# A change to a kernel

A Trainium2 kernel in raw Bass. Each change is traced through the code before it is run; then its result is given, and at the end why.

## The inputs

From the reference program:

~~~python
kernel_name = 'mk_conv_preact_d1_conv_nhwc768_9e1717'
_drawn_inputs = setup_inputs
def setup_inputs(seed: int = 0):
    np.random.seed(seed)
    _w = jnp.asarray
    def _rec_inputs():
        import jax
        import jax.numpy as jnp
        _gk = jax.random.key(seed)
        x = -0.0001538 + 1 * jax.random.normal(jax.random.fold_in(_gk, 1), (8, 32, 32, 768), jnp.float32)
        return x
    x = _rec_inputs()
    def _L0_conv_setup():
        import jax, jax.numpy as jnp
        import numpy as np
        B, Hs, Ws, DIM = (8, 32, 32, 768)
        NH, HD = (12, 64)
        def get_rel_pos(size, rel_pos):
            coords = jnp.arange(size)[:, None] - jnp.arange(size)[None, :] + (size - 1)
            return rel_pos[coords]
        key = jax.random.key(seed)
        ks = jax.random.split(key, 7)
        inv = 1.0 / np.sqrt(DIM)
        return {'x': jax.random.normal(ks[0], (B, Hs, Ws, DIM), jnp.float32), 'qkv_w': jax.random.normal(ks[1], (3 * DIM, DIM), jnp.float32) * inv, 'qkv_b': jax.random.normal(ks[2], (3 * DIM,), jnp.float32) * 0.02, 'proj_w': jax.random.normal(ks[3], (DIM, DIM), jnp.float32) * inv, 'proj_b': jax.random.normal(ks[4], (DIM,), jnp.float32) * 0.02, 'rel_pos_h': jax.random.normal(ks[5], (2 * Hs - 1, HD), jnp.float32) * 0.02, 'rel_pos_w': jax.random.normal(ks[6], (2 * Ws - 1, HD), jnp.float32) * 0.02}
    _L0_conv_all = _L0_conv_setup()
    _L0_conv_in = {k: v for k, v in _L0_conv_all.items() if k in ('qkv_w', 'qkv_b', 'proj_w', 'proj_b', 'rel_pos_h', 'rel_pos_w', )}
    del _L0_conv_all
    return {
        "x": x,
        "L0_conv_qkv_w": _L0_conv_in["qkv_w"],
        "L0_conv_qkv_b": _L0_conv_in["qkv_b"],
        "L0_conv_proj_w": _L0_conv_in["proj_w"],
        "L0_conv_proj_b": _L0_conv_in["proj_b"],
        "L0_conv_rel_pos_h": _L0_conv_in["rel_pos_h"],
        "L0_conv_rel_pos_w": _L0_conv_in["rel_pos_w"],
    }
def setup_inputs(seed=0):
    import zlib
    import numpy as np
    out = dict(_drawn_inputs(seed))
    spreads = {}
    factors = {'L0_conv_qkv_b': 2.739,
     'L0_conv_proj_b': 2.841,
     'L0_conv_rel_pos_h': 3.294,
     'L0_conv_rel_pos_w': 2.838}
    for name, (base, spread) in spreads.items():
        noise = np.random.default_rng([zlib.crc32(name.encode()), seed]).standard_normal(out[name].shape)
        drawn = base * np.exp(spread * noise) if base else spread * noise
        out[name] = jnp.asarray(drawn.astype(out[name].dtype))
    for name, factor in factors.items():
        out[name] = (out[name] * factor).astype(out[name].dtype)
    return out
~~~

## The kernel

This version passes the check below. Parts that the changes do not touch are left out, as marked.

~~~python
from contextlib import ExitStack
import numpy as np
import concourse.bass as bass
from concourse import mybir
F32 = mybir.dt.float32
F32R = mybir.dt.float32r
ACT = mybir.ActivationFunctionType
ALU = mybir.AluOpType
AX_X = mybir.AxisListType.X
P = 128
B, HS, WS, C = 8, 32, 32, 768
T = HS * WS
HALF = T // 2
NH, D = 12, 64
NPAIR = NH // 2
NIT = B * NPAIR
CB = C // P
KB = T // P
NREL = 2 * HS - 1
GROUP = C // 32
PER_GROUP = GROUP // CB
EPS = 1e-5
SCALE = float(D) ** -0.5
def positive(value):
    return not isinstance(value, int) or value > 0
def words(ap):
    return ap.bitcast(F32)
def project_qkv(nc, x_t, w_t, bias_cols, group_mean, qk_hi, qk_lo, v_rows):
    QK = 2 * CB
    VN = C // 2
    VG = 2 * (HALF // P)
    NG = QK + VG
    BANKS, SLOTS = 5, 4
    with ExitStack() as ctx:
        sb = lambda name, shape, dt: ctx.enter_context(nc.sbuf_tensor(name, shape, dt))
        sem = lambda name: ctx.enter_context(nc.semaphore(name))
# ... lines 37 to 54 left out
        ps = ctx.enter_context(nc.psum_tensor("ps_qkv", [P, BANKS, HALF], F32))
        ps_stat = ctx.enter_context(nc.psum_tensor("ps_stat", [P, HALF], F32))
# ... lines 57 to 119 left out
            def deviation(i):
                act.wait_ge(var_ready, i + 1)
                nc.scalar.activation(std[:, :], gvar[:, :], ACT.Sqrt).then_inc(std_ready, 1)
            def split_hi(n, h):
                act.wait_ge(x_normed, n + 1)
                nc.scalar.activation(x_hi[:, h], x_raw[:, :, h * HALF:(h + 1) * HALF], ACT.Identity).then_inc(x_hi_done, 1)
# ... lines 126 to 153 left out
        def _(dve):
# ... lines 155 to 164 left out
            STEPS = 2 * CB + 6
# ... lines 166 to 189 left out
            def normalise(n, h, i):
                dve.wait_ge(dve_step, 1 + (i + 1) * STEPS)
                if positive((n - 1) * NG):
                    dve.wait_ge(group_done, (n - 1) * NG)
                xh = x_raw[:, :, h * HALF:(h + 1) * HALF]
                nc.vector.tensor_scalar(xh, xh, gmean[:, 0:1], rstd[:, 1:2], ALU.subtract, ALU.mult).then_inc(x_normed, 1)
                dve.wait_ge(x_hi_done, n + 1)
                nc.vector.tensor_tensor(x_lo[:, h], xh, words(x_hi[:, h]), ALU.subtract).then_inc(x_lo_done, 1)
            def image(i, last):
                normalise(2 * i + 1, 1, i)
                for h in range(2):
# ... lines 201 to 203 left out
                    for g in range(QK):
# ... lines 205 to 210 left out
                        nc.vector.scalar_tensor_tensor(out_lo[:, s, :], ps[:, g % BANKS, :], bias[:, g:g + 1],
                                                       words(out_hi[:, s, :]), ALU.add, ALU.subtract).then_inc(lo_out, 1)
                    if h == 0 and not last:
                        reciprocal_deviation(i + 1)
# ... lines 215 to 223 left out
        def _(pe):
            def group_average(done, ready, col, i):
                pe.wait_ge(ready, i + 1)
                nc.tensor.matmul(ps_stat[:, 0:2], mean4[:, :], col, start=True, stop=True).then_inc(done, 1)
            def image(i, last):
                for h in range(2):
                    n = 2 * i + h
                    pe.wait_ge(x_lo_done, n + 1)
                    for g in range(NG):
                        if BANKS <= g < BANKS + QK:
                            pe.wait_ge(lo_out, n * QK + g - BANKS + 1)
                        else:
                            before = g - BANKS - QK if g >= BANKS else g - BANKS
                            pe.wait_ge(v_out, VG + n * VG + before + 1)
                        if g < QK:
                            out = ps[:, g % BANKS, :]
# ... lines 240 to 267 left out
def attend(nc, qk_hi, qk_lo, v_pairs, rel_tables, one_hots, identity, rel_scratch, den_scratch, rec_scratch, o_pairs):
    q_hi_d, k_hi_d = qk_hi
    q_lo_d, k_lo_d = qk_lo
    SLOTS = 4
    with ExitStack() as ctx:
        sb = lambda name, shape, dt: ctx.enter_context(nc.sbuf_tensor(name, shape, dt))
        pb = lambda name, shape: ctx.enter_context(nc.psum_tensor(name, shape, F32))
        sem = lambda name: ctx.enter_context(nc.semaphore(name))
        two = lambda name, shape, dt: [sb(f"{name}{i}", shape, dt) for i in range(2)]
        q_hi = two("q_hi", [P, 2, T], F32R)
        q_lo = two("q_lo", [P, 2, T], F32R)
        q_max = two("q_max", [P, 2, T], F32R)
        k_hi = two("k_hi", [P, 2, T], F32R)
        k_lo = two("k_lo", [P, 2, T], F32R)
# ... lines 282 to 287 left out
        rel = sb("rel", [P, T], F32)
        prob = sb("prob", [P, 2, SLOTS, T], F32)
# ... lines 290 to 301 left out
        ps_s = pb("ps_s", [P, 2, T])
        ps_o = pb("ps_o", [P, T])
        aux = pb("aux", [P, T])
        own = [slice(0, D), slice(D, P)]
        h_rows = [slice(D, D + HS), slice(0, HS)]
        w_rows = [slice(D + HS, P), slice(HS, D)]
        max_row = [slice(D, D + 1), slice(0, 1)]
        consts_in, consts_out, memsets, table_lo = sem("consts_in"), sem("consts_out"), sem("memsets"), sem("table_lo")
        qp_in, heads_in, offs_stored, rel_in, max_rows_in, o_stored = (
            sem(n) for n in ("qp_in", "heads_in", "offs_stored", "rel_in", "max_rows_in", "o_stored"))
        den_stored, den_in, rec_stored, rec_in = (sem(n) for n in ("den_stored", "den_in", "rec_stored", "rec_in"))
        offs_done, offs_out = sem("offs_done"), sem("offs_out")
        q_copied, rel_hi_done, rel_lo_done = sem("q_copied"), sem("rel_hi_done"), sem("rel_lo_done")
        tile_done, max_done, max_ready, max_t_ps, max_t_done = (
            sem(n) for n in ("tile_done", "max_done", "max_ready", "max_t_ps", "max_t_done"))
        s_done, exp_done, pv_done = sem("s_done"), sem("exp_done"), sem("pv_done")
        sums = [sem("sum0"), sem("sum1")]
        den_done, den_out, rec_small, raw_out, o_done = (
            sem(n) for n in ("den_done", "den_out", "rec_small", "raw_out", "o_done"))
        block = ctx.enter_context(nc.Block())
        SCORES = 2 * KB
        TILES = 2 * 2 * KB
        PER_STEP = (0, 0, 5, 5, 5, 5, 6, 6)
        FIRST_TILE = [sum(PER_STEP[:kb]) for kb in range(KB)]
        MEMSETS = 7
        CONSTS_OUT = 9
        def pairs(engine, pair):
            for n in range(3):
                pair(n, n % 2)
            with engine.Fori(1, NIT // 2 - 2) as j:
                pair(2 * j + 1, 1)
                pair(2 * j + 2, 0)
            for n in range(NIT - 3, NIT):
                pair(n, n % 2)
        def before(n, end):
            return not isinstance(n, int) or n < end
        @block.sync
        def _(sp):
            sp.wait_ge(memsets, 1)
            for a, table in enumerate(rel_tables):
                for e in range(2):
                    sp.dma_start(offs[own[e], 0, a * P + e * D:a * P + e * D + NREL], table).then_inc(consts_in, 16)
            for e in range(2):
                sp.dma_start(rel[own[e], :], one_hots).then_inc(consts_in, 16)
            sp.dma_start(ident[:, :], identity).then_inc(consts_in, 16)
            def load_qp(n):
                sp.dma_start(words(qp_hi[:, :]), q_hi_d[n]).then_inc(qp_in, 16)
                sp.dma_start(words(qp_lo[:, :]), q_lo_d[n]).then_inc(qp_in, 16)
            def load_heads(n, s):
                for dst, src in ((q_hi, q_hi_d), (k_hi, k_hi_d), (q_lo, q_lo_d), (k_lo, k_lo_d)):
                    for e in range(2):
                        sp.dma_start(words(dst[s][own[e], e, :]), src[n][own[e], :]).then_inc(heads_in, 16)
                sp.dma_start(v[s][:, :, :], v_pairs[n]).then_inc(heads_in, 16)
            def store_offs(n, s):
                sp.wait_ge(offs_out, 4 * (n + 1))
                for a in range(2):
                    sp.dma_start(rel_scratch[s, a], offs[:, a, :]).then_inc(offs_stored, 16)
            def load_rel(n, s):
                sp.wait_ge(offs_stored, 32 * (n + 1))
                for a, rows in enumerate((h_rows, w_rows)):
                    for e in range(2):
                        src = bass.AP(rel_scratch.tensor, ((2 * s + a) * P + e * D) * T, [[T, HS], [T + WS, HS], [1, WS]])
                        sp.dma_start(rel[rows[e], :].rearrange("p (a b) -> p a b", b=WS), src).then_inc(rel_in, 16)
            def load_max_rows(n, s):
                sp.wait_ge(max_t_done, n + 1)
                for e in range(2):
                    dst = words(q_max[s][max_row[e], e, :]).rearrange("p (a b) -> p a b", b=P)
                    sp.dma_start(dst, words(mx_t[e * KB:(e + 1) * KB, :])).then_inc(max_rows_in, 16)
            def reshape_denominators(n):
                sp.wait_ge(den_out, n + 1)
                sp.dma_start(den_scratch, den[0:P:D, :]).then_inc(den_stored, 16)
                sp.wait_ge(den_stored, 16 * (n + 1))
                sp.dma_start(den_cols[:, :], den_scratch.rearrange("e (p j) -> (e p) j", j=2 * T // P)).then_inc(den_in, 16)
                sp.wait_ge(rec_small, n + 1)
                sp.dma_start(rec_scratch.rearrange("e (p j) -> (e p) j", j=2 * T // P), rec_cols[:, :]).then_inc(rec_stored, 16)
                if positive(n):
                    sp.wait_ge(o_done, n)
                sp.wait_ge(rec_stored, 16 * (n + 1))
                for e in range(2):
                    src = bass.AP(rec_scratch.tensor, e * T, [[0, D], [1, T]])
                    sp.dma_start(rec[own[e], :], src).then_inc(rec_in, 16)
            def store_o(n):
                sp.wait_ge(o_done, n + 1)
                sp.dma_start(o_pairs[n], o[:, :]).then_inc(o_stored, 16)
            load_qp(0)
            sp.wait_ge(memsets, MEMSETS)
            load_heads(0, 0)
            store_offs(0, 0)
            load_qp(1)
            sp.wait_ge(consts_out, CONSTS_OUT)
            load_rel(0, 0)
            store_offs(1, 1)
            load_qp(2)
            sp.wait_ge(rel_lo_done, 4)
            load_rel(1, 1)
            load_max_rows(0, 0)
            def pair(n, s):
                if before(n, NIT - 2):
                    store_offs(n + 2, s)
                if before(n, NIT - 1):
                    if positive(KB * n):
                        sp.wait_ge(pv_done, KB * n)
                    load_heads(n + 1, 1 - s)
                if before(n, NIT - 2):
                    sp.wait_ge(rel_lo_done, 4 * (n + 2))
                if before(n, NIT - 3):
                    load_qp(n + 3)
                if before(n, NIT - 2):
                    load_rel(n + 2, s)
                if positive(n):
                    reshape_denominators(n - 1)
                    store_o(n - 1)
                if before(n, NIT - 1):
                    load_max_rows(n + 1, 1 - s)
            pairs(sp, pair)
            reshape_denominators(NIT - 1)
            store_o(NIT - 1)
            sp.wait_ge(o_stored, 16 * NIT)
        @block.gpsimd
        def _(pool):
            nc.gpsimd.memset(offs[:, 0, 0:2 * P], 0.0).then_inc(memsets, 1)
            nc.gpsimd.memset(ones[:, :], 1.0).then_inc(memsets, 1)
            for s in range(2):
                nc.gpsimd.memset(words(k_lo[s][:, :, :]), 0.0).then_inc(memsets, 1)
                nc.gpsimd.memset(words(q_max[s][:, :, :]), 0.0).then_inc(memsets, 1)
            nc.gpsimd.memset(mx[:, :], 0.0).then_inc(memsets, 1)
            def pair(n, s):
                for kb in range(1, KB):
                    pool.wait_ge(exp_done, SCORES * n + 2 * kb + 1)
                    if kb == 1:
                        if positive(n):
                            pool.wait_ge(den_done, n)
                        nc.gpsimd.tensor_tensor(prob_sum[:, 0, :], prob[:, 0, 0, :], prob[:, 0, 1, :], ALU.add).then_inc(sums[0], 1)
                    else:
                        pool.wait_ge(sums[0], (KB - 1) * n + kb - 1)
                        nc.gpsimd.tensor_tensor(prob_sum[:, 0, :], prob_sum[:, 0, :], prob[:, 0, kb % SLOTS, :],
                                                ALU.add).then_inc(sums[0], 1)
            pairs(pool, pair)
        @block.scalar
        def _(act):
            act.wait_ge(consts_in, 16 * 7)
            nc.scalar.activation(rel_hi[:, :, :], offs[:, 0, 0:2 * P], ACT.Identity).then_inc(consts_out, 1)
            for s in range(2):
                for e in range(2):
                    nc.scalar.activation(k_hi[s][own[1 - e], e, :], rel[own[1 - e], :], ACT.Identity).then_inc(consts_out, 1)
            act.wait_ge(memsets, MEMSETS)
            for s in range(2):
                for e in range(2):
                    nc.scalar.activation(k_lo[s][max_row[e], e, :], rel[max_row[e], :], ACT.Identity,
                                         scale=0.0, bias=1.0).then_inc(consts_out, 1)
            act.wait_ge(table_lo, 1)
            def copy_offs(n):
                for c in range(4):
                    act.wait_ge(offs_done, 4 * n + c + 1)
                    if c == 0 and positive(n):
                        act.wait_ge(offs_stored, 32 * n)
                    nc.scalar.activation(offs[:, c // 2, (c % 2) * HALF:(c % 2 + 1) * HALF],
                                         aux[:, (c % 2) * HALF:(c % 2 + 1) * HALF], ACT.Identity).then_inc(offs_out, 1)
            def rel_high(n, s, e):
                if e == 0:
                    act.wait_ge(rel_in, 64 * (n + 1))
                nc.scalar.activation(q_hi[s][h_rows[e], e, :], rel[h_rows[e], :], ACT.Identity).then_inc(rel_hi_done, 1)
                nc.scalar.activation(q_hi[s][w_rows[e], e, :].rearrange("p (h w) -> p h w", w=WS),
                                     rel[w_rows[e], :].rearrange("p (w h) -> p h w", h=HS), ACT.Identity).then_inc(rel_hi_done, 1)
            def copy_q(n, s):
                act.wait_ge(heads_in, 16 * 9 * (n + 1))
                for e in range(2):
                    nc.scalar.activation(q_max[s][own[e], e, :], words(q_hi[s][own[e], e, :]), ACT.Identity).then_inc(q_copied, 1)
            def copy_output(n):
                act.wait_ge(pv_done, KB * (n + 1))
                if positive(n):
                    act.wait_ge(o_done, n)
                nc.scalar.activation(raw[:, :], ps_o[:, :], ACT.Identity).then_inc(raw_out, 1)
            def copy_denominators(n):
                act.wait_ge(den_done, n + 1)
                if positive(n):
                    act.wait_ge(den_stored, 16 * n)
                nc.scalar.activation(den[:, :], aux[:, :], ACT.Identity).then_inc(den_out, 1)
            copy_offs(0)
            copy_offs(1)
            rel_high(0, 0, 0)
            rel_high(0, 0, 1)
            copy_q(0, 0)
            def pair(n, s):
                if before(n, NIT - 2):
                    copy_offs(n + 2)
                for kb in range(KB):
                    for e in range(2):
                        act.wait_ge(s_done, SCORES * n + 2 * kb + e + 1)
                        if positive(KB * n + kb - SLOTS + 1):
                            act.wait_ge(pv_done, KB * n + kb - SLOTS + 1)
                            summed = max(kb - SLOTS, 1) if kb >= SLOTS else kb - SLOTS + 1
                            act.wait_ge(sums[e], (KB - 1) * n + summed)
                        nc.scalar.activation(prob[:, e, kb % SLOTS, :], ps_s[:, e, :], ACT.Exp).then_inc(exp_done, 1)
                    if kb < 2 and before(n, NIT - 1):
                        rel_high(n + 1, 1 - s, kb)
                    if kb == 0 and positive(n):
                        copy_output(n - 1)
                    if kb == 1 and positive(n):
                        copy_denominators(n - 1)
                    if kb == 2 and before(n, NIT - 1):
                        copy_q(n + 1, 1 - s)
            pairs(act, pair)
            copy_output(NIT - 1)
            copy_denominators(NIT - 1)
        @block.vector
        def _(dve):
            dve.wait_ge(consts_out, 1)
            nc.vector.tensor_tensor(rel_lo[:, :, :].rearrange("p a b -> p (a b)"), offs[:, 0, 0:2 * P],
                                    words(rel_hi[:, :, :]).rearrange("p a b -> p (a b)"), ALU.subtract).then_inc(table_lo, 1)
            dve.wait_ge(memsets, MEMSETS)
            def rel_low(n, s, e):
                dve.wait_ge(rel_hi_done, 4 * n + 2 * e + 2)
                nc.vector.tensor_tensor(q_lo[s][h_rows[e], e, :], rel[h_rows[e], :], words(q_hi[s][h_rows[e], e, :]),
                                        ALU.subtract).then_inc(rel_lo_done, 1)
                q_lo_w, q_hi_w = (x[s][w_rows[e], e, :].rearrange("p (h w) -> p h w", w=WS) for x in (q_lo, q_hi))
                nc.vector.tensor_tensor(q_lo_w, rel[w_rows[e], :].rearrange("p (w h) -> p h w", h=HS), words(q_hi_w),
                                        ALU.subtract).then_inc(rel_lo_done, 1)
            def row_max(n, t):
                dve.wait_ge(tile_done, TILES * n + t + 1)
                if t == 0 and positive(n):
                    dve.wait_ge(max_ready, n)
                nc.vector.reduce_max(half_max[:, t:t + 1], aux[:, (t % 2) * HALF:(t % 2 + 1) * HALF], AX_X).then_inc(max_done, 1)
            def negate_max(n):
                dve.wait_ge(max_done, TILES * (n + 1))
                if positive(n):
                    dve.wait_ge(max_t_ps, n)
                nc.vector.reduce_max(mx[:, 0:2 * KB], half_max[:, :].rearrange("p (t h) -> p t h", h=2), AX_X).then_inc(max_ready, 1)
                dve.wait_ge(max_t_ps, n + 1)
                if positive(n):
                    dve.wait_ge(max_rows_in, 32 * n)
                nc.vector.tensor_scalar(mx_t[:, :], aux[0:2 * KB, 0:P], -1.0, None, ALU.mult).then_inc(max_t_done, 1)
            def add(n, kb):
                dve.wait_ge(exp_done, SCORES * n + 2 * kb + 2)
                if kb == 1:
                    if positive(n):
                        dve.wait_ge(den_done, n)
                    nc.vector.tensor_tensor(prob_sum[:, 1, :], prob[:, 1, 0, :], prob[:, 1, 1, :], ALU.add).then_inc(sums[1], 1)
                else:
                    dve.wait_ge(sums[1], (KB - 1) * n + kb - 1)
                    nc.vector.tensor_tensor(prob_sum[:, 1, :], prob_sum[:, 1, :], prob[:, 1, kb % SLOTS, :],
                                            ALU.add).then_inc(sums[1], 1)
            def invert_denominators(n):
                dve.wait_ge(den_in, 16 * (n + 1))
                if positive(n):
                    dve.wait_ge(rec_stored, 16 * n)
                nc.vector.reciprocal(rec_cols[:, :], den_cols[:, :]).then_inc(rec_small, 1)
            def normalise(n):
                dve.wait_ge(rec_in, 32 * (n + 1))
                dve.wait_ge(raw_out, n + 1)
                if positive(n):
                    dve.wait_ge(o_stored, 16 * n)
                nc.vector.tensor_tensor(o[:, :], raw[:, :], rec[:, :], ALU.mult).then_inc(o_done, 1)
            rel_low(0, 0, 0)
            rel_low(0, 0, 1)
            for t in range(TILES):
                row_max(0, t)
            negate_max(0)
            def pair(n, s):
                for kb in range(KB):
                    if kb >= 2:
                        add(n, kb - 1)
                    elif kb == 0 and positive(n):
                        add(n - 1, KB - 1)
                    if kb < 2 and before(n, NIT - 1):
                        rel_low(n + 1, 1 - s, kb)
                    if before(n, NIT - 1):
                        for t in range(FIRST_TILE[kb], FIRST_TILE[kb] + PER_STEP[kb]):
                            row_max(n + 1, t)
                    if kb == 3 and positive(n):
                        invert_denominators(n - 1)
                    if kb == 6 and positive(n):
                        normalise(n - 1)
                if before(n, NIT - 1):
                    negate_max(n + 1)
# ... lines 577 to 579 left out
            normalise(NIT - 1)
        @block.tensor
        def _(pe):
            def offsets(n):
                pe.wait_ge(qp_in, 32 * (n + 1))
                for c in range(4):
                    a, half = c // 2, c % 2
                    if c < 2:
                        if positive(n - 1):
                            pe.wait_ge(max_t_done, n - 1)
                        elif isinstance(n, int) and n == 1:
                            pe.wait_ge(offs_out, 4)
                    else:
                        pe.wait_ge(offs_out, 4 * n + c - 1)
                    for j, (table, q) in enumerate(((rel_hi, qp_hi), (rel_hi, qp_lo), (rel_lo, qp_hi))):
                        if a == 0:
                            moving = q[:, half * HALF:(half + 1) * HALF]
                        else:
                            moving = q[:, :].rearrange("p (h w) -> p w h", w=WS)[:, half * WS // 2:(half + 1) * WS // 2, :]
                        mm = nc.tensor.matmul(aux[:, half * HALF:(half + 1) * HALF], table[:, a, :], moving,
                                              start=(j == 0), stop=(j == 2))
                    mm.then_inc(offs_done, 1)
            def max_tile(n, s, t):
                e, qb, half = t // (2 * KB), t // 2 % KB, t % 2
                if t == 0:
                    if before(n, NIT - 1):
                        pe.wait_ge(offs_out, 4 * (n + 2))
                    if positive(n - 1):
                        pe.wait_ge(den_out, n - 1)
                    pe.wait_ge(heads_in, 16 * 9 * (n + 1))
                if t >= 2:
                    pe.wait_ge(max_done, TILES * n + t - 1)
                if t % (2 * KB) == 0:
                    pe.wait_ge(rel_hi_done, 4 * n + 2 * e + 2)
                mm = nc.tensor.matmul(aux[:, half * HALF:(half + 1) * HALF], q_hi[s][:, e, qb * P:(qb + 1) * P],
                                      k_hi[s][:, e, half * HALF:(half + 1) * HALF], start=True, stop=True)
                mm.then_inc(tile_done, 1)
            def transpose_max(n):
                pe.wait_ge(max_ready, n + 1)
                nc.tensor.transpose(aux[:, 0:P], mx[:, :], ident[:, :]).then_inc(max_t_ps, 1)
            def scores(n, s, e, kb):
                keys = slice(kb * P, (kb + 1) * P)
                if kb == 0 and e == 0:
                    pe.wait_ge(heads_in, 16 * 9 * (n + 1))
                    pe.wait_ge(rel_lo_done, 4 * (n + 1))
                    pe.wait_ge(q_copied, 2 * (n + 1))
                if positive(SCORES * n + 2 * (kb - 1) + e + 1):
                    pe.wait_ge(exp_done, SCORES * n + 2 * (kb - 1) + e + 1)
                for j, (k, q) in enumerate(((k_hi, q_hi), (k_hi, q_lo), (k_lo, q_max))):
                    if j == 2 and kb == 0 and e == 0:
                        pe.wait_ge(max_rows_in, 32 * (n + 1))
                    for half in range(2):
                        cols = slice(half * HALF, (half + 1) * HALF)
                        mm = nc.tensor.matmul(ps_s[:, e, cols], k[s][:, e, keys], q[s][:, e, cols],
                                              start=(j == 0), stop=(j == 2))
                mm.then_inc(s_done, 1)
            def values(n, s, kb, half):
                if half == 0:
                    pe.wait_ge(exp_done, SCORES * n + 2 * kb + 2)
                for e in range(2):
                    cols = slice(half * HALF, (half + 1) * HALF)
                    mm = nc.tensor.matmul(ps_o[own[e], cols], v[s][:, kb, own[e]], prob[:, e, kb % SLOTS, cols],
                                          start=(kb == 0), stop=(kb == KB - 1))
                if half == 1:
                    mm.then_inc(pv_done, 1)
            def denominators(n):
                if before(n, NIT - 3):
                    pe.wait_ge(offs_out, 4 * (n + 4))
                if before(n, NIT - 1):
                    pe.wait_ge(max_t_done, n + 2)
                for e in range(2):
                    pe.wait_ge(sums[e], (KB - 1) * (n + 1))
                for half in range(2):
                    for e in range(2):
                        cols = slice(half * HALF, (half + 1) * HALF)
                        mm = nc.tensor.matmul(aux[own[e], cols], ones[:, :], prob_sum[:, e, cols], start=True, stop=True)
                mm.then_inc(den_done, 1)
            pe.wait_ge(memsets, MEMSETS)
            pe.wait_ge(consts_out, CONSTS_OUT)
            pe.wait_ge(table_lo, 1)
            offsets(0)
            offsets(1)
            for t in range(TILES):
                max_tile(0, 0, t)
            transpose_max(0)
            def pair(n, s):
                if before(n, NIT - 2):
                    offsets(n + 2)
                for kb in range(KB):
                    t, tiles = FIRST_TILE[kb], PER_STEP[kb] if before(n, NIT - 1) else 0
                    scores(n, s, 0, kb)
                    for i in range(tiles - tiles // 3 - 2):
                        max_tile(n + 1, 1 - s, t + i)
                    t += max(tiles - tiles // 3 - 2, 0)
                    scores(n, s, 1, kb)
                    for i in range(tiles // 3):
                        max_tile(n + 1, 1 - s, t + i)
                    t += tiles // 3
                    if kb == 1 and positive(n):
                        denominators(n - 1)
                        pe.wait_ge(raw_out, n)
                    if kb >= 1 or positive(n):
                        m, ms, mkb = (n, s, kb - 1) if kb else (n - 1, 1 - s, KB - 1)
                        values(m, ms, mkb, 0)
                        if tiles:
                            max_tile(n + 1, 1 - s, t)
                        values(m, ms, mkb, 1)
                        if tiles:
                            max_tile(n + 1, 1 - s, t + 1)
                if before(n, NIT - 1):
                    transpose_max(n + 1)
            pairs(pe, pair)
            values(NIT - 1, 1, KB - 1, 0)
            values(NIT - 1, 1, KB - 1, 1)
            denominators(NIT - 1)
def project_out(nc, x_t, o_pairs, w_t, v_bias_cols, bias_cols, out_t):
    with ExitStack() as ctx:
        sb = lambda name, shape, dt: ctx.enter_context(nc.sbuf_tensor(name, shape, dt))
        sem = lambda name: ctx.enter_context(nc.semaphore(name))
# ... lines 699 to 708 left out
        ps = ctx.enter_context(nc.psum_tensor("ps_y", [P, CB, HALF], F32))
# ... lines 710 to 717 left out
        def _(sp):
            sp.dma_start(v_bias[:, :], v_bias_cols).then_inc(bias_in, 16)
            sp.dma_start(bias[:, :], bias_cols).then_inc(bias_in, 16)
            sp.dma_start(w_raw[:, :, :], w_t.rearrange("(k p) n -> p k n", p=P)).then_inc(w_in, 16)
            def load(i, h):
                cols = slice(h * HALF, (h + 1) * HALF)
                sp.dma_start(o_raw[:, h], o_pairs[i].rearrange("j p t -> p j t")[:, :, cols]).then_inc(o_in[h], 16)
                sp.dma_start(x_res[:, h], x_t[i].rearrange("(k p) t -> p k t", p=P)[:, :, cols]).then_inc(x_in[h], 16)
            load(0, 0)
            load(0, 1)
            def image(i, last):
                for h in range(2):
                    n = 2 * i + h
                    for g in range(CB):
                        sp.wait_ge(y_done, n * CB + g + 1)
                        sp.dma_start(out_t[i, g * P:(g + 1) * P, h * HALF:(h + 1) * HALF], y[:, g, :]).then_inc(y_stored[g], 16)
                    if not last:
                        sp.wait_ge(o_lo_done, n + 1)
                        load(i + 1, h)
            image(0, False)
            with sp.Fori(1, B - 1) as i:
                image(i, False)
            image(B - 1, True)
            for g in range(CB):
                sp.wait_ge(y_stored[g], 16 * 2 * B)
        @block.scalar
        def _(act):
            act.wait_ge(w_in, 16)
            nc.scalar.activation(w_hi[:, :, :], w_raw[:, :, :], ACT.Identity).then_inc(w_hi_done, 1)
            act.wait_ge(bias_in, 32)
            def split_hi(i, h, n):
                act.wait_ge(o_in[h], 16 * (i + 1))
                if not (isinstance(n, int) and n < 2):
                    act.wait_ge(block_done, (n - 1) * CB)
                for k in range(CB):
                    nc.scalar.activation(o_hi[:, h, k, :], o_raw[:, h, k, :], ACT.Identity,
                                         bias=v_bias[:, k:k + 1]).then_inc(o_hi_done, 1)
            split_hi(0, 0, 0)
            split_hi(0, 1, 1)
            with act.Fori(0, B - 1) as i:
                for h in range(2):
                    split_hi(i + 1, h, 2 * i + 2 + h)
        @block.vector
        def _(dve):
            dve.wait_ge(w_hi_done, 1)
            nc.vector.tensor_tensor(w_lo[:, :, :], w_raw[:, :, :], words(w_hi[:, :, :]), ALU.subtract).then_inc(w_lo_done, 1)
            dve.wait_ge(bias_in, 32)
            def split_lo(n, h):
# ... lines 766 to 781 left out
            def image(i):
                for h in range(2):
                    finish(i, 2 * i + h, h)
                    split_lo(2 * i + h + 2, h)
# ... lines 786 to 791 left out
        def _(pe):
            pe.wait_ge(w_lo_done, 1)
            def image(i, first):
                for h in range(2):
                    n = 2 * i + h
                    pe.wait_ge(o_lo_done, n + 1)
                    for g in range(CB):
                        if not (first and h == 0):
                            pe.wait_ge(y_done, (n - 1) * CB + g + 1)
                        cols = slice(g * P, (g + 1) * P)
                        for k in range(CB):
                            for j, (w, o) in enumerate(((w_hi, o_hi), (w_hi, o_lo), (w_lo, o_hi))):
                                mm = nc.tensor.matmul(ps[:, g, :], w[:, k, cols], o[:, h, k, :],
                                                      start=(k == 0 and j == 0), stop=(k == CB - 1 and j == 2))
                        mm.then_inc(block_done, 1)
            image(0, True)
            with pe.Fori(1, B) as i:
                image(i, False)
def build(nc, io):
    scratch = lambda name, shape: nc.dram_tensor(name, shape, F32, kind="Internal").ap()
# ... lines 812 to 834 left out
def kernel(x, L0_conv_qkv_w, L0_conv_qkv_b, L0_conv_proj_w, L0_conv_proj_b, L0_conv_rel_pos_h, L0_conv_rel_pos_w):
    import concourse.bacc as bacc
    from concourse.bass_utils import run_bass_kernel_spmd
    cols = lambda v: np.ascontiguousarray(np.asarray(v).reshape(-1, P).T)
# ... lines 839 to 851 left out
    io = {n: nc.dram_tensor(n, a.shape, F32, kind="ExternalInput").ap() for n, a in arrays.items()}
    io["out_t"] = nc.dram_tensor("out_t", (B, C, T), F32, kind="ExternalOutput").ap()
# ... lines 854 to 858 left out
~~~

## The check

Each version is built for the chip and then run in the instruction-level simulator with its race detector on. The run must end, and the outputs must be finite and agree with the reference within bounds. A version can fail by a data race, a semaphore race, a deadlock, NaN or inf, wrong values, a read of memory that it has not written, or a refusal by the build. The simulator fills memory that was never written with NaN and refuses most reads of bytes that still belong to an earlier tile.

## Change 1, to the kernel above

~~~diff
--- before.py
+++ after.py
@@ -307,11 +307,12 @@
         w_rows = [slice(D + HS, P), slice(HS, D)]
         max_row = [slice(D, D + 1), slice(0, 1)]
         consts_in, consts_out, memsets, table_lo = sem("consts_in"), sem("consts_out"), sem("memsets"), sem("table_lo")
-        qp_in, heads_in, offs_stored, rel_in, max_rows_in, o_stored = (
-            sem(n) for n in ("qp_in", "heads_in", "offs_stored", "rel_in", "max_rows_in", "o_stored"))
+        qp_in, hi_in, lo_v_in, offs_stored, rel_in, max_rows_in, o_stored = (
+            sem(n) for n in ("qp_in", "hi_in", "lo_v_in", "offs_stored", "rel_in", "max_rows_in", "o_stored"))
         den_stored, den_in, rec_stored, rec_in = (sem(n) for n in ("den_stored", "den_in", "rec_stored", "rec_in"))
         offs_done, offs_out = sem("offs_done"), sem("offs_out")
-        q_copied, rel_hi_done, rel_lo_done = sem("q_copied"), sem("rel_hi_done"), sem("rel_lo_done")
+        q_copied, rel_hi_done = sem("q_copied"), sem("rel_hi_done")
+        rel_lo_done = [sem("rel_lo_done0"), sem("rel_lo_done1")]
         tile_done, max_done, max_ready, max_t_ps, max_t_done = (
             sem(n) for n in ("tile_done", "max_done", "max_ready", "max_t_ps", "max_t_done"))
         s_done, exp_done, pv_done = sem("s_done"), sem("exp_done"), sem("pv_done")
@@ -321,7 +322,7 @@
         block = ctx.enter_context(nc.Block())
         SCORES = 2 * KB
         TILES = 2 * 2 * KB
-        PER_STEP = (0, 0, 5, 5, 5, 5, 6, 6)
+        PER_STEP = (0, 3, 5, 5, 5, 6, 6, 2)
         FIRST_TILE = [sum(PER_STEP[:kb]) for kb in range(KB)]
         MEMSETS = 7
         CONSTS_OUT = 9
@@ -333,6 +334,14 @@
                 pair(2 * j + 2, 0)
             for n in range(NIT - 3, NIT):
                 pair(n, n % 2)
+        def rel_low(engine, n, s, e, axis):
+            engine.wait_ge(rel_hi_done, 4 * n + 2 * e + 1 + axis)
+            if axis == 0:
+                low, raw_rows, high = q_lo[s][h_rows[e], e, :], rel[h_rows[e], :], words(q_hi[s][h_rows[e], e, :])
+            else:
+                low, high = (x[s][w_rows[e], e, :].rearrange("p (h w) -> p h w", w=WS) for x in (q_lo, q_hi))
+                raw_rows, high = rel[w_rows[e], :].rearrange("p (w h) -> p h w", h=HS), words(high)
+            engine.tensor_tensor(low, raw_rows, high, ALU.subtract).then_inc(rel_lo_done[e], 1)
         def before(n, end):
             return not isinstance(n, int) or n < end
         @block.sync
@@ -347,11 +356,16 @@
             def load_qp(n):
                 sp.dma_start(words(qp_hi[:, :]), q_hi_d[n]).then_inc(qp_in, 16)
                 sp.dma_start(words(qp_lo[:, :]), q_lo_d[n]).then_inc(qp_in, 16)
-            def load_heads(n, s):
-                for dst, src in ((q_hi, q_hi_d), (k_hi, k_hi_d), (q_lo, q_lo_d), (k_lo, k_lo_d)):
+            def load_high(n, s):
+                for e in range(2):
+                    for dst, src in ((q_hi, q_hi_d), (k_hi, k_hi_d)):
+                        sp.dma_start(words(dst[s][own[e], e, :]), src[n][own[e], :]).then_inc(hi_in, 16)
+            def load_low(n, s):
+                for dst, src in ((q_lo, q_lo_d), (k_lo, k_lo_d)):
                     for e in range(2):
-                        sp.dma_start(words(dst[s][own[e], e, :]), src[n][own[e], :]).then_inc(heads_in, 16)
-                sp.dma_start(v[s][:, :, :], v_pairs[n]).then_inc(heads_in, 16)
+                        sp.dma_start(words(dst[s][own[e], e, :]), src[n][own[e], :]).then_inc(lo_v_in, 16)
+            def load_v(n, s):
+                sp.dma_start(v[s][:, :, :], v_pairs[n]).then_inc(lo_v_in, 16)
             def store_offs(n, s):
                 sp.wait_ge(offs_out, 4 * (n + 1))
                 for a in range(2):
@@ -385,31 +399,41 @@
                 sp.dma_start(o_pairs[n], o[:, :]).then_inc(o_stored, 16)
             load_qp(0)
             sp.wait_ge(memsets, MEMSETS)
-            load_heads(0, 0)
+            load_high(0, 0)
             store_offs(0, 0)
             load_qp(1)
             sp.wait_ge(consts_out, CONSTS_OUT)
             load_rel(0, 0)
+            load_low(0, 0)
+            load_v(0, 0)
             store_offs(1, 1)
             load_qp(2)
-            sp.wait_ge(rel_lo_done, 4)
+            for e in range(2):
+                sp.wait_ge(rel_lo_done[e], 2)
             load_rel(1, 1)
             load_max_rows(0, 0)
             def pair(n, s):
+                if before(n, NIT - 1):
+                    if positive(SCORES * n):
+                        sp.wait_ge(s_done, SCORES * n)
+                    load_high(n + 1, 1 - s)
                 if before(n, NIT - 2):
                     store_offs(n + 2, s)
                 if before(n, NIT - 1):
+                    load_low(n + 1, 1 - s)
                     if positive(KB * n):
                         sp.wait_ge(pv_done, KB * n)
-                    load_heads(n + 1, 1 - s)
+                    load_v(n + 1, 1 - s)
+                if positive(n):
+                    reshape_denominators(n - 1)
                 if before(n, NIT - 2):
-                    sp.wait_ge(rel_lo_done, 4 * (n + 2))
+                    for e in range(2):
+                        sp.wait_ge(rel_lo_done[e], 2 * (n + 2))
                 if before(n, NIT - 3):
                     load_qp(n + 3)
                 if before(n, NIT - 2):
                     load_rel(n + 2, s)
                 if positive(n):
-                    reshape_denominators(n - 1)
                     store_o(n - 1)
                 if before(n, NIT - 1):
                     load_max_rows(n + 1, 1 - s)
@@ -419,14 +443,23 @@
             sp.wait_ge(o_stored, 16 * NIT)
         @block.gpsimd
         def _(pool):
+            def low_rows(n, s, axis):
+                rel_low(pool, n, s, 1, axis)
+                pool.wait_ge(rel_lo_done[1], 2 * n + axis + 1)
             nc.gpsimd.memset(offs[:, 0, 0:2 * P], 0.0).then_inc(memsets, 1)
             nc.gpsimd.memset(ones[:, :], 1.0).then_inc(memsets, 1)
             for s in range(2):
                 nc.gpsimd.memset(words(k_lo[s][:, :, :]), 0.0).then_inc(memsets, 1)
                 nc.gpsimd.memset(words(q_max[s][:, :, :]), 0.0).then_inc(memsets, 1)
             nc.gpsimd.memset(mx[:, :], 0.0).then_inc(memsets, 1)
+            pool.wait_ge(memsets, MEMSETS)
+            low_rows(0, 0, 0)
+            low_rows(0, 0, 1)
             def pair(n, s):
                 for kb in range(1, KB):
+                    if kb in (4, 5) and before(n, NIT - 1):
+                        pool.wait_ge(sums[0], (KB - 1) * n + kb - 1)
+                        low_rows(n + 1, 1 - s, kb - 4)
                     pool.wait_ge(exp_done, SCORES * n + 2 * kb + 1)
                     if kb == 1:
                         if positive(n):
@@ -450,8 +483,8 @@
                     nc.scalar.activation(k_lo[s][max_row[e], e, :], rel[max_row[e], :], ACT.Identity,
                                          scale=0.0, bias=1.0).then_inc(consts_out, 1)
             act.wait_ge(table_lo, 1)
-            def copy_offs(n):
-                for c in range(4):
+            def copy_offs(n, chunks=range(4)):
+                for c in chunks:
                     act.wait_ge(offs_done, 4 * n + c + 1)
                     if c == 0 and positive(n):
                         act.wait_ge(offs_stored, 32 * n)
@@ -464,7 +497,7 @@
                 nc.scalar.activation(q_hi[s][w_rows[e], e, :].rearrange("p (h w) -> p h w", w=WS),
                                      rel[w_rows[e], :].rearrange("p (w h) -> p h w", h=HS), ACT.Identity).then_inc(rel_hi_done, 1)
             def copy_q(n, s):
-                act.wait_ge(heads_in, 16 * 9 * (n + 1))
+                act.wait_ge(hi_in, 16 * 4 * (n + 1))
                 for e in range(2):
                     nc.scalar.activation(q_max[s][own[e], e, :], words(q_hi[s][own[e], e, :]), ACT.Identity).then_inc(q_copied, 1)
             def copy_output(n):
@@ -482,24 +515,28 @@
             rel_high(0, 0, 0)
             rel_high(0, 0, 1)
             copy_q(0, 0)
+            def exp(n, kb, e):
+                act.wait_ge(s_done, SCORES * n + 2 * kb + e + 1)
+                if positive(KB * n + kb - SLOTS + 1):
+                    act.wait_ge(pv_done, KB * n + kb - SLOTS + 1)
+                    summed = max(kb - SLOTS, 1) if kb >= SLOTS else kb - SLOTS + 1
+                    act.wait_ge(sums[e], (KB - 1) * n + summed)
+                nc.scalar.activation(prob[:, e, kb % SLOTS, :], ps_s[:, e, :], ACT.Exp).then_inc(exp_done, 1)
             def pair(n, s):
                 if before(n, NIT - 2):
-                    copy_offs(n + 2)
+                    copy_offs(n + 2, (0, 1, 2))
                 for kb in range(KB):
-                    for e in range(2):
-                        act.wait_ge(s_done, SCORES * n + 2 * kb + e + 1)
-                        if positive(KB * n + kb - SLOTS + 1):
-                            act.wait_ge(pv_done, KB * n + kb - SLOTS + 1)
-                            summed = max(kb - SLOTS, 1) if kb >= SLOTS else kb - SLOTS + 1
-                            act.wait_ge(sums[e], (KB - 1) * n + summed)
-                        nc.scalar.activation(prob[:, e, kb % SLOTS, :], ps_s[:, e, :], ACT.Exp).then_inc(exp_done, 1)
-                    if kb < 2 and before(n, NIT - 1):
-                        rel_high(n + 1, 1 - s, kb)
+                    exp(n, kb, 0)
+                    if kb == 0 and before(n, NIT - 2):
+                        copy_offs(n + 2, (3,))
+                    if kb == 1 and positive(n):
+                        copy_denominators(n - 1)
+                    exp(n, kb, 1)
                     if kb == 0 and positive(n):
                         copy_output(n - 1)
-                    if kb == 1 and positive(n):
-                        copy_denominators(n - 1)
-                    if kb == 2 and before(n, NIT - 1):
+                    if kb in (0, 2) and before(n, NIT - 1):
+                        rel_high(n + 1, 1 - s, kb // 2)
+                    if kb == 3 and before(n, NIT - 1):
                         copy_q(n + 1, 1 - s)
             pairs(act, pair)
             copy_output(NIT - 1)
@@ -510,13 +547,6 @@
             nc.vector.tensor_tensor(rel_lo[:, :, :].rearrange("p a b -> p (a b)"), offs[:, 0, 0:2 * P],
                                     words(rel_hi[:, :, :]).rearrange("p a b -> p (a b)"), ALU.subtract).then_inc(table_lo, 1)
             dve.wait_ge(memsets, MEMSETS)
-            def rel_low(n, s, e):
-                dve.wait_ge(rel_hi_done, 4 * n + 2 * e + 2)
-                nc.vector.tensor_tensor(q_lo[s][h_rows[e], e, :], rel[h_rows[e], :], words(q_hi[s][h_rows[e], e, :]),
-                                        ALU.subtract).then_inc(rel_lo_done, 1)
-                q_lo_w, q_hi_w = (x[s][w_rows[e], e, :].rearrange("p (h w) -> p h w", w=WS) for x in (q_lo, q_hi))
-                nc.vector.tensor_tensor(q_lo_w, rel[w_rows[e], :].rearrange("p (w h) -> p h w", h=HS), words(q_hi_w),
-                                        ALU.subtract).then_inc(rel_lo_done, 1)
             def row_max(n, t):
                 dve.wait_ge(tile_done, TILES * n + t + 1)
                 if t == 0 and positive(n):
@@ -552,8 +582,8 @@
                 if positive(n):
                     dve.wait_ge(o_stored, 16 * n)
                 nc.vector.tensor_tensor(o[:, :], raw[:, :], rec[:, :], ALU.mult).then_inc(o_done, 1)
-            rel_low(0, 0, 0)
-            rel_low(0, 0, 1)
+            rel_low(dve, 0, 0, 0, 0)
+            rel_low(dve, 0, 0, 0, 1)
             for t in range(TILES):
                 row_max(0, t)
             negate_max(0)
@@ -563,14 +593,15 @@
                         add(n, kb - 1)
                     elif kb == 0 and positive(n):
                         add(n - 1, KB - 1)
-                    if kb < 2 and before(n, NIT - 1):
-                        rel_low(n + 1, 1 - s, kb)
+                    if kb == 0 and before(n, NIT - 1):
+                        rel_low(dve, n + 1, 1 - s, 0, 0)
+                        rel_low(dve, n + 1, 1 - s, 0, 1)
                     if before(n, NIT - 1):
                         for t in range(FIRST_TILE[kb], FIRST_TILE[kb] + PER_STEP[kb]):
                             row_max(n + 1, t)
                     if kb == 3 and positive(n):
                         invert_denominators(n - 1)
-                    if kb == 6 and positive(n):
+                    if kb == 5 and positive(n):
                         normalise(n - 1)
                 if before(n, NIT - 1):
                     negate_max(n + 1)
@@ -580,9 +611,9 @@
             normalise(NIT - 1)
         @block.tensor
         def _(pe):
-            def offsets(n):
+            def offsets(n, chunks=range(4)):
                 pe.wait_ge(qp_in, 32 * (n + 1))
-                for c in range(4):
+                for c in chunks:
                     a, half = c // 2, c % 2
                     if c < 2:
                         if positive(n - 1):
@@ -606,7 +637,7 @@
                         pe.wait_ge(offs_out, 4 * (n + 2))
                     if positive(n - 1):
                         pe.wait_ge(den_out, n - 1)
-                    pe.wait_ge(heads_in, 16 * 9 * (n + 1))
+                    pe.wait_ge(hi_in, 16 * 4 * (n + 1))
                 if t >= 2:
                     pe.wait_ge(max_done, TILES * n + t - 1)
                 if t % (2 * KB) == 0:
@@ -617,22 +648,25 @@
             def transpose_max(n):
                 pe.wait_ge(max_ready, n + 1)
                 nc.tensor.transpose(aux[:, 0:P], mx[:, :], ident[:, :]).then_inc(max_t_ps, 1)
-            def scores(n, s, e, kb):
+            def scores(n, s, e, kb, j):
                 keys = slice(kb * P, (kb + 1) * P)
-                if kb == 0 and e == 0:
-                    pe.wait_ge(heads_in, 16 * 9 * (n + 1))
-                    pe.wait_ge(rel_lo_done, 4 * (n + 1))
-                    pe.wait_ge(q_copied, 2 * (n + 1))
-                if positive(SCORES * n + 2 * (kb - 1) + e + 1):
-                    pe.wait_ge(exp_done, SCORES * n + 2 * (kb - 1) + e + 1)
-                for j, (k, q) in enumerate(((k_hi, q_hi), (k_hi, q_lo), (k_lo, q_max))):
-                    if j == 2 and kb == 0 and e == 0:
-                        pe.wait_ge(max_rows_in, 32 * (n + 1))
-                    for half in range(2):
-                        cols = slice(half * HALF, (half + 1) * HALF)
-                        mm = nc.tensor.matmul(ps_s[:, e, cols], k[s][:, e, keys], q[s][:, e, cols],
-                                              start=(j == 0), stop=(j == 2))
-                mm.then_inc(s_done, 1)
+                if j == 0:
+                    if kb == 0 and e == 0:
+                        pe.wait_ge(lo_v_in, 16 * 5 * (n + 1))
+                        for i in range(2):
+                            pe.wait_ge(rel_lo_done[i], 2 * (n + 1))
+                        pe.wait_ge(q_copied, 2 * (n + 1))
+                    if positive(SCORES * n + 2 * (kb - 1) + e + 1):
+                        pe.wait_ge(exp_done, SCORES * n + 2 * (kb - 1) + e + 1)
+                if j == 2 and kb == 0 and e == 0:
+                    pe.wait_ge(max_rows_in, 32 * (n + 1))
+                k, q = ((k_hi, q_hi), (k_hi, q_lo), (k_lo, q_max))[j]
+                for half in range(2):
+                    cols = slice(half * HALF, (half + 1) * HALF)
+                    mm = nc.tensor.matmul(ps_s[:, e, cols], k[s][:, e, keys], q[s][:, e, cols],
+                                          start=(j == 0), stop=(j == 2))
+                if j == 2:
+                    mm.then_inc(s_done, 1)
             def values(n, s, kb, half):
                 if half == 0:
                     pe.wait_ge(exp_done, SCORES * n + 2 * kb + 2)
@@ -662,32 +696,47 @@
             for t in range(TILES):
                 max_tile(0, 0, t)
             transpose_max(0)
+            def first_step(n, s):
+                more = before(n, NIT - 2)
+                if more:
+                    offsets(n + 2, (0, 1))
+                for e in range(2):
+                    scores(n, s, e, 0, 0)
+                    scores(n, s, e, 0, 1)
+                for e in range(2):
+                    if more:
+                        offsets(n + 2, (2 + e,))
+                    scores(n, s, e, 0, 2)
+                if positive(n):
+                    values(n - 1, 1 - s, KB - 1, 0)
+                    values(n - 1, 1 - s, KB - 1, 1)
+            def step(n, s, kb):
+                t, last = FIRST_TILE[kb], FIRST_TILE[kb] + PER_STEP[kb] if before(n, NIT - 1) else 0
+                def tile():
+                    nonlocal t
+                    if t < last:
+                        max_tile(n + 1, 1 - s, t)
+                        t += 1
+                for e in range(2):
+                    for j in range(3):
+                        if (3 * e + j) % 2 == 0 and kb > 1:
+                            tile()
+                        scores(n, s, e, kb, j)
+                    if e == 0 and kb == 1 and positive(n):
+                        denominators(n - 1)
+                if kb == 1 and positive(n):
+                    pe.wait_ge(raw_out, n)
+                tile()
+                values(n, s, kb - 1, 0)
+                if kb == KB - 1 and before(n, NIT - 1):
+                    transpose_max(n + 1)
+                tile()
+                values(n, s, kb - 1, 1)
+                tile()
             def pair(n, s):
-                if before(n, NIT - 2):
-                    offsets(n + 2)
-                for kb in range(KB):
-                    t, tiles = FIRST_TILE[kb], PER_STEP[kb] if before(n, NIT - 1) else 0
-                    scores(n, s, 0, kb)
-                    for i in range(tiles - tiles // 3 - 2):
-                        max_tile(n + 1, 1 - s, t + i)
-                    t += max(tiles - tiles // 3 - 2, 0)
-                    scores(n, s, 1, kb)
-                    for i in range(tiles // 3):
-                        max_tile(n + 1, 1 - s, t + i)
-                    t += tiles // 3
-                    if kb == 1 and positive(n):
-                        denominators(n - 1)
-                        pe.wait_ge(raw_out, n)
-                    if kb >= 1 or positive(n):
-                        m, ms, mkb = (n, s, kb - 1) if kb else (n - 1, 1 - s, KB - 1)
-                        values(m, ms, mkb, 0)
-                        if tiles:
-                            max_tile(n + 1, 1 - s, t)
-                        values(m, ms, mkb, 1)
-                        if tiles:
-                            max_tile(n + 1, 1 - s, t + 1)
-                if before(n, NIT - 1):
-                    transpose_max(n + 1)
+                first_step(n, s)
+                for kb in range(1, KB):
+                    step(n, s, kb)
             pairs(pe, pair)
             values(NIT - 1, 1, KB - 1, 0)
             values(NIT - 1, 1, KB - 1, 1)
~~~

### Trace

1. The diff, hunk by hunk.
 - Semaphores: `heads_in` becomes `hi_in` and `lo_v_in`; `rel_lo_done` becomes two.
 - `PER_STEP` is redistributed.
 - `rel_low` becomes a shared helper with an axis; it reads `rel` and `q_hi` and writes `q_lo`.
 - SP: `load_heads` splits into `load_high` (4 DMAs), `load_low` (4) and `load_v` (1). `load_high` moves to the head of `pair` behind `s_done`; `load_low` loses the `pv_done` wait; `reshape_denominators` moves up.
 - Pool takes `rel_low` for e=1 at kb 4 and 5.
 - ACT: chunk 3 of `copy_offs` follows `exp(n,0,0)`; `copy_q` moves to kb 3.
 - DVE: `rel_low` for e=0 only; `normalise` moves to kb 5.
 - PE: `scores` is split by j; `first_step` and `step` interleave `aux` work with `ps_s` groups.

2. Tile counts. 0+3+5+5+5+6+6+2 = 32 = `TILES` (2·2·8). Step kb=1 offers three `tile()` calls after the scores, and needs 3. Steps kb>1 offer one at 3e+j = 0, 2, 4 plus three later, so 6, and need at most 6. In kb=7 both tiles come before `transpose_max`. DVE walks the same `FIRST_TILE` ranges. This closes.

3. `aux` order in `first_step`. Chunks 0 and 1 of `offsets(n+2)` wait `max_t_done` n+1, so the last maxima and the transpose have been read. Chunk 2 waits `offs_out` 4(n+2)+1 and chunk 3 waits +2. ACT copies 0, 1, 2 and then needs `s_done` 16n+1 for `exp(n,0,0)`; PE gives that after chunk 2, and issues chunk 3 next. Does ACT chunk 2 hang? Its matmul follows only j=0,1 of the scores, which need `exp_done` 16n, all from the previous pair. No cycle.

4. `denominators(n-1)` in kb=1 waits `offs_out` 4(n+3) and `max_t_done` n+1. ACT's chunk 3 precedes `exp(n,0,1)`, so that is reachable. `copy_denominators(n-1)` needs `s_done` 16n+3 through `exp(n,1,0)`, and the e=0 scores are issued before the denominators. The first `max_tile(n+1, ..., 0)` then waits `den_out` n. No overlap on `aux` and no cycle.

5. The `ps_s` groups stay open while other matmuls run. Each e has 1024 fp32, two banks of its own, and `aux` is another tensor, so no foreign `start` clears their bits: the Trainium skill's PSUM page limits the clearing to one 2 KiB bank.

6. Pool `rel_low`. `pool` has no PSUM operand here; the two SBUF inputs start at partitions 0 and 0, or 32 and 32. At kb=4 it waits `sums[0]` 7n+3, which is the three sums issued so far. `rel_hi_done` 4(n+1)+3 and +4 come from ACT after kb 2. Each axis is waited on afterwards. Both `rel_lo_done` semaphores have one in-order producer. `load_rel(n+2)` waits both, so `rel` is not overwritten early. Closed.

7. Data reuse by the moved loads. `load_high(n+1, 1-s)` waits `s_done` 16n: every score of pair n-1 is finished, and `copy_q(n-1)` was forced by `q_copied`. `load_low` follows the same wait, and `q_lo`, `k_lo` are read only by scores. `load_v` keeps `pv_done` 8n. The bytes are free at each of these.

8. `reshape_denominators(n-1)` before the `rel_lo_done` waits: it needs ACT's kb 1, then DVE's `invert_denominators` at kb 3. Nothing there needs `load_rel(n+2)`. DVE's `normalise` at kb 5 gets `rec_in` afterwards. No cycle.

9. Now the counts on DMA semaphores. The Trainium skill's DMA page warns that where two DMAs in flight share a semaphore, a wait can pass on the later DMA's increments before the earlier has landed. Is load set n+1 always issued only after set n's waits?
 `hi_in`, middle n: `max_tile(n,...,0)` waits 64(n+1) in pair n-1, before the scores that bring `s_done` to 16n. `copy_q(n)` sits at ACT kb 3, ahead of exps that later scores need. Ordered.
 First trip: SP issues `load_high(1,1)` after `load_max_rows(0,0)`, whose `max_t_done` 1 follows PE's wait for 64. ACT's `copy_q(0,0)` wait for 64 is not behind any SP wait: `offs_out` 8 and `rel_lo_done` come from instructions before it. The first four DMAs have already landed there, so the value cannot mislead ACT, but its wait is unordered with the new increments. A weak point.

10. `lo_v_in`: waited only in `scores(n, s, 0, 0, 0)`, for 80(n+1). `load_low(n+1)` in pair n is issued after `s_done` 16n and, for n < NIT-2, after `store_offs(n+2)`, which waits `offs_out` 4(n+3). Chunk 3 of `offsets(n+2)` is issued by PE after `scores(n,0,0,0)` in `first_step`, so that wait has passed. For n=0: `offs_out` 12, again behind it. Ordered up to n = 45.

11. The tail. NIT = 48, and n = 45, 46, 47 are static. At n = 46, `before(46, 46)` is false, so `store_offs` is skipped, while `before(46, 47)` is true. SP runs: wait `s_done` 736, `load_high(47)`, `load_low(47)`, then wait `pv_done` 368, `load_v(47)`. The only waits ahead of `load_low(47)` are `s_done` 736 and the previous pair's, ending with `max_t_done` 47. Does any of them imply that PE passed `lo_v_in` 80·47 = 3760? `s_done` 736 is the scores of pair 45; `max_t_done` 47 comes from `transpose_max(46)` in kb 7 of pair 45. Both precede `first_step(46)`.

12. Is set 46 known to have landed? `load_low(46)` and `load_v(46)` were issued in SP's pair 45, and nobody waits on `lo_v_in` for them before `first_step(46)`. Without another order, the four DMAs of `load_low(47)` (64 counts) could be in flight with `load_v(46)` (16 counts) and `load_low(46)`. The base is 80·46 = 3680; 64 more come from `load_low(46)`, and the last 16 might then come either from `load_v(46)` or from a DMA of `load_low(47)`. The wait for 3760 could then be met by different increments, and `v[0]` or the low rows of pair 46 could be read before landing. Issue order on SP gives no completion order, as that DMA page also states. Before the change, `load_heads(47)` came after `pv_done` 368, whose last value matmul follows `scores(46,0)`; the removed position carried the order.

13. n = 47 loads nothing, so no later case. The remaining hunks (`copy_q`, `max_tile`) only rename counts: 64 = 4·16 and 80 = 5·16 agree with the DMA numbers.

14. Weighing. The engine cycles, `aux` ordering and buffer reuse close. The point not closed above is the `lo_v_in` wait at n = 46 against the increments of `load_low(47)`; the first-trip `hi_in` wait on ACT is a lesser instance of the same kind, and comes earlier. In time the older DMAs will probably have landed, so values would stay right, but a detector that goes by order is expected to report a semaphore race.

Verdict before the run: it fails with a semaphore race (chance of passing: 10 in 100).

### Result

The version passed the check.

## Why change 1 passed

A near version failed with a data race:

~~~text
RaceCondition: Serialization hazard (Pool instruction with Q7 core 2 reading SBUF partitions 32-47 then Pool instruction with Q7 core 0 reading SBUF partitions 32-47): the earlier instruction is Pool instruction #19 and engine Pool is only synchronized with Pool instructions through #17 when the current instruction issues; two Q7 cores both reading, or both writing, the same 16 SBUF partitions at the same time can corrupt data and hang the Pool engine (seen on trn2 hardware). Make the Pool engine wait for the earlier instruction's completion before it issues the current one.
Earlier instruction:
[cut]
~~~

From that version to this one:

~~~diff
--- before.py
+++ after.py
@@ -444,4 +444,7 @@
         @block.gpsimd
         def _(pool):
+            def low_rows(n, s, axis):
+                rel_low(pool, n, s, 1, axis)
+                pool.wait_ge(rel_lo_done[1], 2 * n + axis + 1)
             nc.gpsimd.memset(offs[:, 0, 0:2 * P], 0.0).then_inc(memsets, 1)
             nc.gpsimd.memset(ones[:, :], 1.0).then_inc(memsets, 1)
@@ -450,10 +453,12 @@
                 nc.gpsimd.memset(words(q_max[s][:, :, :]), 0.0).then_inc(memsets, 1)
             nc.gpsimd.memset(mx[:, :], 0.0).then_inc(memsets, 1)
-            rel_low(pool, 0, 0, 1, 0)
-            rel_low(pool, 0, 0, 1, 1)
+            pool.wait_ge(memsets, MEMSETS)
+            low_rows(0, 0, 0)
+            low_rows(0, 0, 1)
             def pair(n, s):
                 for kb in range(1, KB):
                     if kb in (4, 5) and before(n, NIT - 1):
-                        rel_low(pool, n + 1, 1 - s, 1, kb - 4)
+                        pool.wait_ge(sums[0], (KB - 1) * n + kb - 1)
+                        low_rows(n + 1, 1 - s, kb - 4)
                     pool.wait_ge(exp_done, SCORES * n + 2 * kb + 1)
                     if kb == 1:
~~~

The most fragile place is Pool's new `rel_low` work. Under the message's rule, two Q7 cores that both read, or both write, the same 16 partitions must be separated by a completion wait. A compute instruction's cores count from its operand's start partition. The adds, as in `prob_sum[:, 0, :]`, start at 0, so core 2 reads 32-47. The axis 1 `rel_low` for e=1 uses `w_rows[1]`, which is 32 to 63, so core 0 reads 32-47.

In the near version the `rel_low` at kb=5 followed the kb=4 add without a wait. Among the printed Pool instructions the message fits only that pair: it names core 2 and then core 0, both reading, and only the axis 1 `rel_low` starts at 32. Now `pool.wait_ge(sums[0], (KB - 1) * n + kb - 1)` asks for 7n+4 there, exactly the adds of kb 1 to 4.

In the other direction, `pool.wait_ge(rel_lo_done[1], 2 * n + axis + 1)`, called with n+1 and axis 1, asks for 2n+4, so the kb=5 add starts after it. At the start, `pool.wait_ge(memsets, MEMSETS)` adds no order that was missing: `rel_low` already waits for `rel_hi_done`, which ACT raises only after its own `act.wait_ge(memsets, MEMSETS)`. The added waits were not run one at a time. In the printed lines, every Pool instruction of the kernel before the change starts at partition 0.

The trace in hindsight. Steps 11 and 12 took the `lo_v_in` wait at n = 46 to be unordered, and step 14 fixed the forecast by expecting the checker to report it. The run reported nothing. The counts recheck: `s_done` 736 and `max_t_done` 47 do not imply that PE passed 3760, but between `load_v(46)` and `load_low(47)` SP waits for `rec_stored` in `reshape_denominators(44)`, which steps 11 and 12 did not weigh.

Step 14's "lesser instance of the same kind" is false. Step 9 itself shows that `max_t_done` 1 follows PE's wait for `hi_in` 64, so the first four DMAs had landed before `load_high(1, 1)`; ACT's wait cannot be met by wrong increments. Step 13's "only rename counts" is false too: `copy_q` also moves from kb 2 to kb 3, as step 1 lists, and its wait and that of `max_tile` now cover four DMAs instead of nine.

Step 6 noted "start at partitions 0 and 0, or 32 and 32" and the waits, but did not map the Q7 cores from those starts or say what the waits separate. It quoted only 7n+3 at kb=4, where axis 0 shares its cores with the adds; the deciding value is 7n+4 at kb=5. Comparing `w_rows` with the adds' start 0 would have shown it.

To carry over. When work moves to Pool on operands starting at another partition than its neighbours, map the Q7 cores from each start and check for a completion wait in both directions, shared reads included.
